# A change to a kernel

A Trainium2 kernel in raw Bass. Each change is traced through the code before it is run; then its result is given, and at the end why.

## The inputs

From the reference program:

~~~python
kernel_name = 'mk_adaln_ffn_d1_seqx_r8_2f0212'
~~~

The reference program's inputs, by name, type and shape:

~~~text
x: float32 [128, 32, 512]
itok_B_78_3631: int32 [128]
L0_cond_log_dt: float32 [32]
L0_cond_C: float32 [32, 64, 2]
L0_cond_log_A_real: float32 [32, 64]
L0_cond_A_imag: float32 [32, 64]
L0_cond_D: float32 [32]
L0_ffn_gate_w: float32 [1376, 512]
L0_ffn_up_w: float32 [1376, 512]
L0_ffn_down_w: float32 [512, 1376]
L0_ffn_gate_w_scale: float32 []
L0_ffn_up_w_scale: float32 []
L0_ffn_down_w_scale: float32 []
L0_ffn_gate_in_scale: float32 []
L0_ffn_up_in_scale: float32 []
L0_ffn_down_in_scale: float32 []
~~~

## The kernel

This version passes the check below. Parts that the changes do not touch are left out, as marked.

~~~python
from contextlib import ExitStack
import math
import numpy as np
import concourse.bass as bass
from concourse import mybir
F32 = mybir.dt.float32
F32R = mybir.dt.float32r
BF16 = mybir.dt.bfloat16
I32 = mybir.dt.int32
ALU = mybir.AluOpType
ACT = mybir.ActivationFunctionType
P = 128
B, C, L = 128, 32, 512
N = 64
I = 1376
HB = 4
NBLK = C // HB
TOK = HB * B
LB = L // P
CH = -(-I // P)
TAIL = I - (CH - 1) * P
PAIRS = (CH + 1) // 2
KA, KB = 16, 32
# ... lines 24 to 36 stand in the diff
LN2_LO = 0.6931471805599453 - LN2_HI
INV_2PI = 1.0 / (2 * math.pi)
PI2_1 = 6.28125
PI2_2 = 2 * math.pi - PI2_1
PI_IN = 3.1415925
def width(c):
    return P if c < CH - 1 else TAIL
# ... lines 44 to 51 stand in the diff
        def sem(name):
            return ctx.enter_context(nc.semaphore(name))
        def bank(name):
            return ctx.enter_context(nc.psum_tensor(name, [P, 512], F32))
        gate_ps = [bank(f"gate_ps{i}") for i in range(2)]
        up_ps = [bank(f"up_ps{i}") for i in range(2)]
        down_ps = [bank(f"down_ps{i}") for i in range(2)]
        y_ps = [bank(f"y_ps{i}") for i in range(2)]
        wg = sb("wg", [P, LB, I], BF16)
        wu = sb("wu", [P, LB, I], BF16)
        wd = sb("wd", [P, CH, L], BF16)
        prm = sb("prm", [P, 5 * C])
        cst = sb("cst", [P, M + 5 + LB])
        scl = sb("scl", [P, 6])
        dsk = sb("dsk", [1, C])
        leni = sb("leni", [P, B], I32)
# ... lines 68 to 90 stand in the diff
            flat = flat if flat.dtype == F32 else flat.bitcast(F32)
            return flat[:, C * lo:C * (lo + n)].rearrange("p (c m) -> p c m", m=n)
        ang, g1 = inside(xres[0], 0, M), inside(xres[0], M, KA)
# ... lines 94 to 100 stand in the diff
        conv_in = [sem(f"conv_in{i}") for i in range(2)]
        xres_in = [sem(f"xres_in{i}") for i in range(2)]
        chain = sem("chain")
        zeros_set, k_stored = sem("zeros_set"), [sem(f"k_stored{i}") for i in range(len(K_GROUPS))]
        toep_first = [sem(f"toep_first{h}") for h in range(HB)]
        parts_ready, decay_ready, gabs_ready = sem("parts_ready"), sem("decay_ready"), sem("gabs_ready")
        small_ang_ready, small_sin_ready = sem("small_ang_ready"), sem("small_sin_ready")
        ang_ready, sin_ready = sem("ang_ready"), sem("sin_ready")
# ... lines 109 to 123 stand in the diff
            if not (isinstance(v, int) and v <= 0):
                eng.wait_ge(s, v)
        def k_in_bank(i):
            hs = K_GROUPS[i]
            bank = (down_ps[0], down_ps[1], y_ps[1])[i]
            return (bank[0:KA, 0:len(hs) * KB].rearrange("p (h b) -> p h b", b=KB), slice(hs[0], hs[-1] + 1))
        block = ctx.enter_context(nc.Block())
        @block.sync
        def _(sp):
            sp.dma_start(prm[:], params).then_inc(params_in, 16)
            sp.dma_start(cst[:], consts).then_inc(consts_in, 16)
            sp.dma_start(scl[:], scales.partition_broadcast(P)).then_inc(scales_in, 16)
# ... lines 136 to 148 stand in the diff
                sp.dma_start(out[:, bass.ts(g, HB), :], xres[par][:]).then_inc(stored[par], 16)
# ... lines 150 to 171 stand in the diff
                at_least(sp, y_ready, HB * (g - 1))
                load_x_t(g, par)
                load_toep(g, par)
            def turn(g, par, half, conv):
                at_least(sp, out_done, EMPTY + HB * (g - 1))
# ... lines 177 to 184 stand in the diff
                turn(2 * j + 2, 0, j + 1, True)
                turn(2 * j + 3, 1, j + 1, True)
            turn(NBLK - 2, 0, NBLK // 2 - 1, False)
            turn(NBLK - 1, 1, NBLK // 2 - 1, False)
            sp.wait_ge(out_done, EMPTY + HB * (NBLK - 1))
            store(NBLK - 2, 0)
            for t in range(HB):
# ... lines 192 to 198 stand in the diff
            pool.dma_start(wg[:], wg_d).then_inc(weights_in, 16)
            pool.dma_start(wu[:], wu_d).then_inc(weights_in, 16)
            pool.dma_start(wd[:, 0:CH - 1, :],
                           wd_d[0:(CH - 1) * P, :].rearrange("(k p) n -> p k n", p=P)).then_inc(weights_in, 16)
            pool.dma_start(wd[0:TAIL, CH - 1, :], wd_d[(CH - 1) * P:I, :]).then_inc(weights_in, 16)
            count = [0]
            def link(ins):
                count[0] += 1
                ins.then_inc(pool_chain, 1)
                pool.wait_ge(pool_chain, count[0])
            gp = nc.gpsimd
            pool.wait_ge(decay_ready, 1)
            def s(i):
                return sm[:, i, :]
            link(gp.tensor_scalar(s(19), s(14), -87.0, None, ALU.max))
            link(gp.tensor_scalar(s(20), s(19), LOG2E, MAGIC, ALU.mult, ALU.add))
            link(gp.tensor_scalar(s(20), s(20), MAGIC, None, ALU.subtract))
            for ln2 in (LN2_HI, LN2_LO):
                link(gp.tensor_scalar(s(21), s(20), ln2, None, ALU.mult))
                link(gp.tensor_tensor(s(19), s(19), s(21), ALU.subtract))
            link(gp.tensor_scalar(s(22), s(19), 1.0 / math.factorial(7), None, ALU.mult))
            for d in range(6, 0, -1):
                link(gp.tensor_scalar(s(22), s(22), 1.0 / math.factorial(d), None, ALU.add))
                link(gp.tensor_tensor(s(22), s(22), s(19), ALU.mult))
            link(gp.tensor_scalar(s(23).bitcast(I32), s(20), 127.0, 2.0 ** 23, ALU.add, ALU.mult))
            link(gp.tensor_tensor(s(22), s(22), s(23), ALU.mult))
            link(gp.tensor_scalar(s(23), s(23), -1.0, None, ALU.add))
            link(gp.tensor_tensor(s(24), s(22), s(23), ALU.add))
            gp.tensor_scalar(s(25), s(24), 1.0, None, ALU.add)
            cr, ci, ai = (prm[:, i * C:(i + 1) * C] for i in (3, 4, 2))
            gp.tensor_tensor(s(34), ci, ai, ALU.mult)
            gp.tensor_tensor(s(35), cr, s(9), ALU.mult)
            gp.tensor_tensor(s(36), cr, ai, ALU.mult)
            link(gp.tensor_tensor(s(37), ci, s(9), ALU.mult))
            gp.tensor_tensor(s(34), s(34), s(35), ALU.subtract)
            link(gp.tensor_tensor(s(36), s(36), s(37), ALU.add))
            pool.wait_ge(norm_ready, 1)
            gp.tensor_tensor(s(34), s(34), s(32), ALU.mult)
            gp.tensor_tensor(s(36), s(36), s(32), ALU.mult).then_inc(parts_ready, 1)
            pool.wait_ge(dec_ready, 1)
            pool.wait_ge(sin_ready, 3)
# ... lines 240 to 286 stand in the diff
            nc.scalar.activation(dec, dec, ACT.Exp).then_inc(dec_ready, 1)
            act.wait_ge(small_ang_ready, 1)
            nc.scalar.activation(sm[:, 12:14, :], sm[:, 10:12, :], ACT.Sin).then_inc(small_sin_ready, 1)
            act.wait_ge(ang_ready, 2)
            nc.scalar.activation(gcos, ang[:, :, KB:], ACT.Abs).then_inc(gabs_ready, 1)
            nc.scalar.activation(gsin, ang[:, :, KB:], ACT.Sin).then_inc(sin_ready, 1)
# ... lines 293 to 332 stand in the diff
                    w = width(c)
                    at_least(act, gate_ready, n + 1)
                    at_least(act, prod_done, n - 1)
# ... lines 336 to 375 stand in the diff
            pe.wait_ge(g_ready, 1)
            for i, hs in enumerate(K_GROUPS):
                if hs[-1] >= C // 2:
                    pe.wait_ge(e2_ready, 2)
                for h in hs:
                    last = nc.tensor.matmul(k_in_bank(i)[0][:, h - hs[0]], g1[:, h], e2[:, h], start=True, stop=True)
                last.then_inc(k_ready, 1)
            pe.wait_ge(weights_in, 64)
            for n in range(WARM):
                last = nc.tensor.matmul(up_ps[n % 2][:], wg[:, 0, 0:P], wg[:, 0, 0:512], start=True, stop=True)
            last.then_inc(down_ready, READ)
            def conv(g, par, half, h, distances):
# ... lines 388 to 409 stand in the diff
                for s in range(HB * c, HB * (c + 1)):
                    t, k = divmod(s, CH)
                    w = width(k)
                    if t == 0:
                        at_least(pe, hq_ready, PAIRS * g + k // 2 + 1)
                    if k == 0:
                        at_least(pe, out_done, EMPTY + HB * g + t - 1)
                    mm = nc.tensor.matmul(down_ps[t % 2][:], hq[par][0:w, k, t * P:(t + 1) * P],
                                          wd[0:w, k, :], start=(k == 0), stop=(k == CH - 1))
                    if k == CH - 1:
# ... lines 420 to 426 stand in the diff
                        for k in range(LB):
                            mm = nc.tensor.matmul(ps[c][:, cols], wt[:, k, c * P:(c + 1) * P],
                                                  yq[0][:, version, k, cols], start=(k == 0), stop=(k == LB - 1))
                        if h == HB - 1:
                            mm.then_inc(ready, 1)
            def slots(g, par, half, down, ahead):
                for c in range(CH):
                    n = CH * g + c
                    b = (par + c) % 2
                    w = width(c)
                    if not (isinstance(n, int) and n < 2):
                        at_least(pe, silu_done, n - 1)
                        at_least(pe, prod_done, n - 1)
                        for lo, hi in (((0, HB - 1), (HB - 1, HB)) if c == 0 else ((0, HB),)):
                            if c == 0:
                                at_least(pe, yq_ready, HB * g + hi)
                            cols = slice(lo * B, hi * B)
                            for ps, wt, version, ready in ((gate_ps, wg, 0, gate_ready), (up_ps, wu, 1, up_ready)):
                                for k in range(LB):
                                    mm = nc.tensor.matmul(ps[b][0:w, cols], wt[:, k, c * P:c * P + w],
                                                          yq[par][:, version, k, cols], start=(k == 0), stop=(k == LB - 1))
                                if hi == HB:
                                    mm.then_inc(ready, 1)
                    for step, h, distances in CONV_PLAN.get(c, ()):
                        if step <= ahead:
                            conv(g + step, (par + step) % 2, half + (1 if step == 2 else par), h, distances)
# ... lines 453 to 460 stand in the diff
            by_channel(1)
            conv(1, 1, 0, 0, [0, 1, 3, 2])
            by_channel(2)
            by_channel(3)
            conv(1, 1, 0, 1, [0, 1, 3])
            slots(0, 0, 0, False, 2)
            with pe.Fori(0, (NBLK - 4) // 2) as j:
                slots(2 * j + 1, 1, j, True, 2)
                slots(2 * j + 2, 0, j + 1, True, 2)
            slots(NBLK - 3, 1, (NBLK - 3) // 2, True, 2)
            slots(NBLK - 2, 0, (NBLK - 2) // 2, True, 1)
            slots(NBLK - 1, 1, None, True, 0)
            last_banks = [y_ps[0], y_ps[1], down_ps[0], down_ps[1]]
            early = CH - 3
            for t, chunks in ((0, range(early)), (1, range(early)), (0, range(early, CH)), (1, range(early, CH)),
                              (2, range(CH)), (3, range(CH))):
                for k in chunks:
                    w = width(k)
                    if t == 0:
                        pe.wait_ge(hq_ready, PAIRS * (NBLK - 1) + k // 2 + 1)
                    if t >= 2 and k == 0:
                        pe.wait_ge(out_done, EMPTY + HB * (NBLK - 1) + t - 3)
                    mm = nc.tensor.matmul(last_banks[t][:], hq[1][0:w, k, t * P:(t + 1) * P],
                                          wd[0:w, k, :], start=(k == 0), stop=(k == CH - 1))
                    if k == CH - 1:
                        mm.then_inc(down_ready, 1)
        @block.vector
        def _(dve):
            v = nc.vector
            done = [0]
            def link(ins):
                done[0] += 1
                ins.then_inc(chain, 1)
                dve.wait_ge(chain, done[0])
            def s(i, n=1):
                return sm[:, i:i + n, :]
            def exp_parts(x, kf, r, q, two_k):
                link(v.tensor_scalar(x, x, -87.0, 88.0, ALU.max, ALU.min))
                link(v.tensor_scalar(kf, x, LOG2E, MAGIC, ALU.mult, ALU.add))
                link(v.tensor_scalar(kf, kf, MAGIC, None, ALU.subtract))
                link(v.scalar_tensor_tensor(r, kf, -LN2_HI, x, ALU.mult, ALU.add))
                link(v.scalar_tensor_tensor(r, kf, -LN2_LO, r, ALU.mult, ALU.add))
                link(v.tensor_scalar(q, r, 1.0 / math.factorial(7), None, ALU.mult))
                for d in range(6, 0, -1):
                    link(v.scalar_tensor_tensor(q, q, 1.0 / math.factorial(d), r, ALU.add, ALU.mult))
                link(v.tensor_scalar(two_k.bitcast(I32), kf, 127.0, 2.0 ** 23, ALU.add, ALU.mult))
            v.memset(fac[:], 0.0).then_inc(out_done, EMPTY)
# ... lines 508 to 510 left out
            link(v.scalar_tensor_tensor(s(8, 2), s(4, 2), 1.0, s(6, 2), ALU.add, ALU.mult))
# ... lines 512 to 514 left out
            def by_h(ap, m):
                return ap.rearrange("p o h -> p h o").broadcast_to([P, C, m])
            multipliers = cst[:, 0:M].rearrange("p (o m) -> p o m", o=1).broadcast_to([P, C, M])
# ... lines 518 to 523 left out
            ang_b, ang_a, turns_b, turns_a = ang[:, :, 0:KB], ang[:, :, KB:], turns[:, :, 0:KB], turns[:, :, KB:]
            v.tensor_scalar(turns_b, ang_b, INV_2PI, cst[:, M + 1:M + 2], ALU.mult, ALU.add)
            v.tensor_scalar(turns_a, ang_a, INV_2PI, MAGIC, ALU.mult, ALU.add)
            v.tensor_tensor(s(32), s(32), s(33), ALU.add)
            link(v.tensor_scalar(s(17, 2), s(15, 2), INV_2PI, MAGIC, ALU.mult, ALU.add))
            v.reciprocal(s(32), s(32)).then_inc(norm_ready, 1)
            v.tensor_scalar(turns_b, turns_b, MAGIC, MAGIC, ALU.add, ALU.subtract)
            v.tensor_scalar(turns_a, turns_a, MAGIC, None, ALU.subtract)
            link(v.tensor_scalar(s(17, 2), s(17, 2), MAGIC, None, ALU.subtract))
            v.scalar_tensor_tensor(ang, turns, -PI2_1, ang, ALU.mult, ALU.add)
            link(v.scalar_tensor_tensor(s(10, 2), s(17, 2), -PI2_1, s(15, 2), ALU.mult, ALU.add))
            v.scalar_tensor_tensor(ang, turns, -PI2_2, ang, ALU.mult, ALU.add)
            link(v.scalar_tensor_tensor(s(10, 2), s(17, 2), -PI2_2, s(10, 2), ALU.mult, ALU.add))
# ... lines 537 to 544 left out
            link(v.tensor_tensor(s(26), s(26), s(24), ALU.add))
# ... lines 546 to 548 left out
            link(v.tensor_tensor(s(30), s(36), s(26), ALU.mult))
            v.tensor_tensor(sm[0:N, 38, :], sm[0:N, 28, :], sm[0:N, 29, :], ALU.add)
            v.tensor_tensor(sm[0:N, 39, :], sm[0:N, 30, :], sm[0:N, 31, :], ALU.subtract)
            v.tensor_tensor(sm[N:P, 38, :], sm[N:P, 30, :], sm[N:P, 31, :], ALU.subtract)
            link(v.scalar_tensor_tensor(sm[N:P, 39, :], sm[N:P, 28, :], -1.0, sm[N:P, 29, :], ALU.mult, ALU.subtract))
            dve.wait_ge(dec_ready, 1)
            dve.wait_ge(sin_ready, 2)
            v.tensor_tensor(g1, gcos, by_h(s(38), KA), ALU.mult)
            link(v.tensor_tensor(g2, gsin, by_h(s(39), KA), ALU.mult))
            link(v.tensor_tensor(g1, g1, g2, ALU.add))
            v.tensor_tensor(g1, g1, dec[:, :, KB:], ALU.mult).then_inc(g_ready, 1)
            dve.wait_ge(scales_in, 48)
            for i in range(len(K_GROUPS)):
                dve.wait_ge(k_ready, i + 1)
# ... lines 563 to 571 stand in the diff
                return scl[:, i:i + 1]
# ... lines 573 to 584 stand in the diff
            last.then_inc(scales_ready, 1)
            dve.wait_ge(scales_ready, 1)
            def mask_y(g, h):
                m = HB * g + h
                q = h % 2
                at_least(dve, y_ready, m + 1)
# ... lines 591 to 632 stand in the diff
                at_least(dve, down_ready, READ + HB * g + t + 1)
                v.scalar_tensor_tensor(xres[par][:, t, :], (ps or down_ps[t % 2])[:], f(S_DOWN), xres[par][:, t, :],
                                       ALU.mult, ALU.add).then_inc(out_done, 1)
# ... lines 636 to 685 stand in the diff
                slots(2 * j + 2, 0, j, False, 2)
# ... lines 687 to 692 stand in the diff
    7: [(2, 0, [0])], 8: [(2, 0, [1, 3])], 9: [(2, 0, [2]), (2, 1, [0])], 10: [(2, 1, [1, 3])],
# ... lines 694 to 705 stand in the diff
    t[:, 0:KB] = np.arange(KB)
    t[:, KB:M] = KB * np.arange(KA)
    phase = np.where(np.arange(P) < N, math.pi / 2, 0.0)
    t[:, M] = phase
    t[:, M + 1] = phase / (2 * math.pi)
    t[:, M + 2] = PI_IN - phase
    t[:, M + 3] = -PI_IN - phase
    t[:, M + 4] = math.pi / 2
    t[:, M + 5:] = np.arange(P)[:, None] + P * np.arange(LB)[None, :]
    return t
def kernel(**inputs):
    import concourse.bacc as bacc
    from concourse.bass_utils import run_bass_kernel_spmd
    a = {k: np.asarray(v) for k, v in inputs.items()}
    x = a["x"]
    xt = x.transpose(1, 2, 0).reshape(NBLK, HB, LB, P, B)[:, :, :, ::-1, :]
    xt = xt.transpose(0, 3, 1, 2, 4).reshape(NBLK, P, HB, L)
    def both(z):
        return np.concatenate([z.T, z.T], axis=0)
    params = np.concatenate([
        np.broadcast_to(a["L0_cond_log_dt"][None, :], (P, C)), both(a["L0_cond_log_A_real"]),
# ... lines 727 to 729 left out
    def by_k(w):
        return w.T.reshape(LB, P, I).transpose(1, 0, 2)
    arrays = {
        "in_xT": xt, "in_x": x, "in_length": a["itok_B_78_3631"], "in_params": params, "in_consts": trig_constants(),
        "in_D": a["L0_cond_D"].reshape(1, C), "in_scales": scales,
# ... lines 735 to 738 left out
    args = [nc.dram_tensor(k, z.shape, mybir.dt.from_np(z.dtype), kind="ExternalInput").ap() for k, z in arrays.items()]
    args.append(nc.dram_tensor("out", (B, C, L), F32, kind="ExternalOutput").ap())
# ... lines 741 to 743 left out
~~~

## The check

Each version is built for the chip and then run in the instruction-level simulator with its race detector on. The run must end, and the outputs must be finite and agree with the reference within bounds. A version can fail by a data race, a semaphore race, a deadlock, NaN or inf, wrong values, a read of memory that it has not written, or a refusal by the build. The simulator fills memory that was never written with NaN and refuses most reads of bytes that still belong to an earlier tile. The race detector takes semaphore waits and drains, with what follows from them, as order. Queue order serves between TensorE's matmuls and transposes, except in the row-tile case below; on another engine it does not order a compute instruction's write after an earlier compute instruction's read, whatever the distance. It also counts as data races, when nothing orders them, two engines on one PSUM bank and 32-partition quadrant, reads included; two matmuls from different row tiles of one tiling mode into one bank and quadrant; and two Pool instructions in which different Q7 cores both read or both write the same 16 partitions, the cores being counted from each operand's start partition. A wait on an engine's compute instruction covers its earlier compute instructions. Most reads of SBUF or PSUM bytes last written under another tensor's name are refused, padding included.

## Change 1, to the kernel above

~~~diff
--- before.py
+++ after.py
@@ -24,13 +24,14 @@
 M = KB + KA
 PADK = P - 1
 ROW = 640
-FP8_MAX = 448.0
 K_GROUPS = [range(0, 4), range(4, 16), range(16, 32)]
 WARM = 14
 READ = 1
 EMPTY = 2
 UP20 = 2.0 ** 20
-FLOOR = 1.5 * 2.0 ** 14
+DOWN20 = 2.0 ** -20
+FLOOR = 1.5 * 2.0 ** -6
+TOP = 448.0 * 2.0 ** -20
 MAGIC = 1.5 * 2.0 ** 23
 LOG2E = 1.4426950408889634
 LN2_HI = 0.693145751953125
@@ -44,8 +45,8 @@
 def pair_rows(e):
     return (P, 2) if e < PAIRS - 1 else (TAIL, 1)
 def adaln_ffn_kernel(nc, xT, xn, length, params, consts, dskip, scales, wg_d, wu_d, wd_d, out):
-    kpad = nc.dram_tensor("kpad_scratch", (2, C, ROW), F32, kind="Internal")
-    toep_d = [bass.AP(kpad, i * C * ROW, [[HB * ROW, NBLK], [1, P], [ROW, HB], [1, L]]) for i in range(2)]
+    kpad = nc.dram_tensor("kpad_scratch", (C, ROW), F32, kind="Internal")
+    toep_d = bass.AP(kpad, 0, [[HB * ROW, NBLK], [1, P], [ROW, HB], [1, L]])
     with ExitStack() as ctx:
         def sb(name, shape, dt=F32):
             return ctx.enter_context(nc.sbuf_tensor(name, shape, dt))
@@ -68,23 +69,21 @@
         lenf = sb("lenf", [P, B])
         mask = sb("mask", [P, LB, B])
         fac = sb("fac", [P, 10])
-        R_GATE, R_UP, S_GATE, S_UP, S_DOWN, R_DOWN, T_UP, R_GATE20, R_UP20 = range(9)
+        R_GATE, R_UP, S_GATE, S_UP, S_DOWN, R_DOWN, T_UP, D_GATE, D_UP = range(9)
         sm = sb("sm", [P, 40, C])
         zrow = sb("zrow", [C, P])
-        toep = [sb(f"toep{i}", [P, 2, HB, L]) for i in range(2)]
-        xhi = [sb(f"xhi{i}", [P, L], F32R) for i in range(2)]
-        xlo = [sb(f"xlo{i}", [P, L], F32R) for i in range(2)]
+        toep = [sb(f"toep{i}", [P, HB, L]) for i in range(2)]
         xt = [sb(f"xt{i}", [P, HB, L]) for i in range(2)]
         xres = [sb(f"xres{i}", [P, HB, L]) for i in range(2)]
         ym = [sb(f"ym{i}", [P, L]) for i in range(2)]
         yv = [sb(f"yv{i}", [P, 2, L]) for i in range(2)]
         yc = [sb(f"yc{i}", [P, 2, L]) for i in range(2)]
-        yt = sb("yt", [P, 2, L])
+        yt = [sb(f"yt{i}", [P, 2, L]) for i in range(2)]
         yq = [sb(f"yq{i}", [P, 2, LB, TOK], BF16) for i in range(2)]
         sil = [sb(f"sil{i}", [P, TOK]) for i in range(2)]
         hv = [sb(f"hv{i}", [P, 2, TOK]) for i in range(2)]
         hc = [sb(f"hc{i}", [P, 2, TOK]) for i in range(2)]
-        ht = sb("ht", [P, 2, TOK])
+        ht = [sb(f"ht{i}", [P, 2, TOK]) for i in range(2)]
         hq = [sb(f"hq{i}", [P, CH, TOK], BF16) for i in range(2)]
         def inside(tile, lo, n):
             flat = tile[:].rearrange("p a b -> p (a b)")
@@ -94,7 +93,7 @@
         turns, g2 = inside(xres[1], 0, M), inside(xres[1], M, KA)
         dec, e2 = inside(hq[0], 0, M), inside(hq[0], M, KB)
         esin, gcos, gsin = inside(hq[1], 0, KB), inside(hq[1], KB, KA), inside(hq[1], KB + KA, KA)
-        krow = [inside(hc[i], 0, KB)[0:KA] for i in range(2)]
+        krow = inside(hc[0], 0, KB)[0:KA]
         params_in, consts_in, scales_in = sem("params_in"), sem("consts_in"), sem("scales_in")
         weights_in = sem("weights_in")
         xt_in = [sem(f"xt_in{i}") for i in range(2)]
@@ -109,15 +108,12 @@
         dec_arg_ready, dec_ready, norm_ready = sem("dec_arg_ready"), sem("dec_ready"), sem("norm_ready")
         pool_chain = sem("pool_chain")
         e2_ready, g_ready, scales_ready = sem("e2_ready"), sem("g_ready"), sem("scales_ready")
-        k_ready, skip_added, khi_ready, klo_ready = (
-            sem("k_ready"), sem("skip_added"), sem("khi_ready"), sem("klo_ready"))
+        k_ready, skip_added, k_copied = sem("k_ready"), sem("skip_added"), sem("k_copied")
         gate_ready, up_ready, silu_done = sem("gate_ready"), sem("up_ready"), sem("silu_done")
-        prod_done, clip_done, abs_ready = sem("prod_done"), sem("clip_done"), sem("abs_ready")
-        t_done, hq_ready = sem("t_done"), sem("hq_ready")
+        prod_done, abs_ready = sem("prod_done"), sem("abs_ready")
+        t_done, hr_done, hq_ready = sem("t_done"), sem("hr_done"), sem("hq_ready")
         y_ready, ym_done, yscaled = sem("y_ready"), sem("ym_done"), sem("yscaled")
-        ymagic_done, yt_done, yq_ready = sem("ymagic_done"), sem("yt_done"), sem("yq_ready")
-        yq_first = sem("yq_first")
-        xhi_ready, xlo_ready, xlo_dve = sem("xhi_ready"), sem("xlo_ready"), sem("xlo_dve")
+        yt_done, yr_done, yq_ready = sem("yt_done"), sem("yr_done"), sem("yq_ready")
         down_ready, out_done = sem("down_ready"), sem("out_done")
         stored = [sem(f"stored{i}") for i in range(2)]
         def at_least(eng, s, v):
@@ -136,13 +132,11 @@
             sp.dma_start(leni[:], length.partition_broadcast(P)).then_inc(scales_in, 16)
             sp.dma_start(dsk[:], dskip).then_inc(scales_in, 16)
             sp.wait_ge(zeros_set, 1)
-            for i in range(2):
-                sp.dma_start(bass.AP(kpad, i * C * ROW, [[ROW, C], [1, PADK]]), zrow[:, 0:PADK]).then_inc(stored[i], 16)
+            sp.dma_start(bass.AP(kpad, 0, [[ROW, C], [1, PADK]]), zrow[:, 0:PADK]).then_inc(stored[0], 16)
             def load_x_t(g, par):
                 sp.dma_start(xt[par][:], xT[g]).then_inc(xt_in[par], 16)
             def load_toep(g, par):
-                for i in range(2):
-                    sp.dma_start(toep[par][:, i], toep_d[i][g]).then_inc(conv_in[par], 16)
+                sp.dma_start(toep[par][:], toep_d[g]).then_inc(conv_in[par], 16)
             def load_res(g, par):
                 sp.dma_start(xres[par][:], xn[:, bass.ts(g, HB), :]).then_inc(xres_in[par], 16)
             def store(g, par):
@@ -150,22 +144,19 @@
             load_x_t(0, 0)
             load_x_t(1, 1)
             sp.wait_ge(stored[0], 16)
-            sp.wait_ge(stored[1], 16)
             def store_k(b):
                 lo, n = K_GROUPS[b][0], len(K_GROUPS[b])
-                for i in range(2):
-                    sp.wait_ge((khi_ready, klo_ready)[i], b + 1)
-                    sp.dma_start(bass.AP(kpad, (i * C + lo) * ROW + PADK, [[KB, KA], [ROW, n], [1, KB]]),
-                                 krow[i][:, lo:lo + n, :]).then_inc(k_stored[b], 16)
+                sp.wait_ge(k_copied, b + 1)
+                sp.dma_start(bass.AP(kpad, lo * ROW + PADK, [[KB, KA], [ROW, n], [1, KB]]),
+                             krow[:, lo:lo + n, :]).then_inc(k_stored[b], 16)
             store_k(0)
-            sp.wait_ge(k_stored[0], 32)
+            sp.wait_ge(k_stored[0], 16)
             for h in range(HB):
-                for i in range(2):
-                    sp.dma_start(toep[0][:, i, h], toep_d[i][0, :, h]).then_inc(toep_first[h], 16)
+                sp.dma_start(toep[0][:, h], toep_d[0, :, h]).then_inc(toep_first[h], 16)
             store_k(1)
             store_k(2)
             load_res(0, 0)
-            sp.wait_ge(k_stored[1], 32)
+            sp.wait_ge(k_stored[1], 16)
             load_toep(1, 1)
             load_res(1, 1)
             def next_conv(g, par):
@@ -177,8 +168,9 @@
                 store(g - 2, par)
                 if conv:
                     next_conv(g + 2, par)
-                at_least(sp, stored[par], 16 * (half + 1))
+                at_least(sp, stored[par], 16 * (half + 1 - par))
                 load_res(g, par)
+            sp.wait_ge(k_stored[2], 16)
             next_conv(2, 0)
             next_conv(3, 1)
             with sp.Fori(0, (NBLK - 4) // 2) as j:
@@ -192,7 +184,7 @@
                 sp.wait_ge(out_done, EMPTY + HB * (NBLK - 1) + t + 1)
                 sp.dma_start(out[:, HB * (NBLK - 1) + t, :], xres[1][:, t, :]).then_inc(stored[1], 16)
             sp.wait_ge(stored[0], 16 * (NBLK // 2 + 1))
-            sp.wait_ge(stored[1], 16 * (NBLK // 2 + HB))
+            sp.wait_ge(stored[1], 16 * (NBLK // 2 - 1 + HB))
         @block.gpsimd
         def _(pool):
             nc.gpsimd.memset(zrow[:], 0.0).then_inc(zeros_set, 1)
@@ -240,47 +232,6 @@
             for i in range(2):
                 hs = slice(i * C // 2, (i + 1) * C // 2)
                 gp.tensor_tensor(e2[:, hs], esin[:, hs], dec[:, hs, 0:KB], ALU.mult).then_inc(e2_ready, 1)
-            def low_part(g, par, h):
-                m = HB * g + h
-                at_least(pool, xhi_ready, m + 1)
-                nc.gpsimd.tensor_tensor(xlo[h % 2][:], xt[par][:, h, :], xhi[h % 2][:].bitcast(F32),
-                                        ALU.subtract).then_inc(xlo_ready, 1)
-            def round_y(g, par, h, versions=2):
-                m = HB * g + h
-                q = h % 2
-                n = versions
-                at_least(pool, ymagic_done, m + 1)
-                at_least(pool, yq_ready, m)
-                nc.gpsimd.tensor_tensor(yt[:, 0:n], yv[q][:, 0:n], yc[q][:, 0:n], ALU.add).then_inc(yt_done, 1)
-                at_least(pool, yt_done, m + 1)
-                at_least(pool, up_ready, CH * (g - 1))
-                nc.gpsimd.tensor_tensor(
-                    yq[par][:, 0:n, :, h * B:(h + 1) * B],
-                    yt[:, 0:n].rearrange("p v (k b) -> p v k b", k=LB),
-                    yc[q][:, 0:n].rearrange("p v (k b) -> p v k b", k=LB), ALU.subtract).then_inc(yq_ready, 1)
-            def turn(g, par, ahead):
-                low_part(g, par, 3)
-                round_y(g, par, 0)
-                round_y(g, par, 1)
-                if ahead:
-                    low_part(g + 1, 1 - par, 0)
-                round_y(g, par, 2)
-                round_y(g, par, 3)
-                if ahead:
-                    low_part(g + 1, 1 - par, 2)
-            low_part(0, 0, 0)
-            low_part(0, 0, 1)
-            low_part(0, 0, 2)
-            low_part(0, 0, 3)
-            for h in range(HB):
-                round_y(0, 0, h, 1)
-            low_part(1, 1, 2)
-            turn(1, 1, True)
-            with pool.Fori(0, (NBLK - 4) // 2) as j:
-                turn(2 * j + 2, 0, True)
-                turn(2 * j + 3, 1, True)
-            turn(NBLK - 2, 0, True)
-            turn(NBLK - 1, 1, False)
         @block.scalar
         def _(act):
             act.wait_ge(dec_arg_ready, 1)
@@ -293,40 +244,30 @@
             act.wait_ge(gabs_ready, 1)
             nc.scalar.activation(gcos, gcos, ACT.Sin, bias=cst[:, M + 4:M + 5], scale=-1.0).then_inc(sin_ready, 1)
             nc.scalar.activation(esin, ang[:, :, 0:KB], ACT.Sin, bias=cst[:, M:M + 1]).then_inc(sin_ready, 1)
-            def high_part(g, par, half, h):
-                m = HB * g + h
-                if h == 0:
-                    at_least(act, xt_in[par], 16 * (half + 1))
-                at_least(act, y_ready, m - 1)
-                nc.scalar.copy(xhi[h % 2][:], xt[par][:, h, :]).then_inc(xhi_ready, 1)
-            high_part(0, 0, 0, 0)
-            high_part(0, 0, 0, 1)
             for i in range(len(K_GROUPS)):
                 act.wait_ge(skip_added, i + 1)
                 k_all, hs = k_in_bank(i)
-                nc.scalar.copy(krow[0][:, hs, :].bitcast(F32R), k_all).then_inc(khi_ready, 1)
+                nc.scalar.copy(krow[:, hs, :], k_all).then_inc(k_copied, 1)
             def scale_y(g, h):
                 m = HB * g + h
                 q = h % 2
                 at_least(act, ym_done, m + 1)
                 at_least(act, yt_done, m - 1)
-                if isinstance(m, int) and 2 <= m < 2 + HB:
-                    act.wait_ge(yq_first, m - 1)
-                nc.scalar.activation(yv[q][:, 0, :], ym[q][:], ACT.Copy, scale=fac[:, R_GATE:R_GATE + 1])
-                nc.scalar.activation(yv[q][:, 1, :], ym[q][:], ACT.Copy, scale=fac[:, R_UP:R_UP + 1])
+                nc.scalar.activation(yv[q][:, 0, :], ym[q][:], ACT.Copy, scale=fac[:, D_GATE:D_GATE + 1])
+                nc.scalar.activation(yv[q][:, 1, :], ym[q][:], ACT.Copy, scale=fac[:, D_UP:D_UP + 1])
             def magnitude_y(g, h):
                 m = HB * g + h
                 q = h % 2
-                at_least(act, yq_ready, m - 1)
-                nc.scalar.activation(yc[q][:, 0, :], ym[q][:], ACT.Abs, scale=fac[:, R_GATE20:R_GATE20 + 1])
+                at_least(act, yr_done, m - 1)
+                nc.scalar.activation(yc[q][:, 0, :], ym[q][:], ACT.Abs, scale=fac[:, R_GATE:R_GATE + 1])
                 nc.scalar.activation(yc[q][:, 1, :], ym[q][:], ACT.Abs,
-                                     scale=fac[:, R_UP20:R_UP20 + 1]).then_inc(yscaled, 1)
-            def abs_prod(m, e):
-                w, n = pair_rows(e)
-                at_least(act, clip_done, m + 1)
-                at_least(act, hq_ready, m - 1)
-                nc.scalar.activation(hc[e % 2][0:w, 0:n], hv[e % 2][0:w, 0:n], ACT.Abs, scale=UP20).then_inc(abs_ready, 1)
-            def slots(g, par, half, first, ahead):
+                                     scale=fac[:, R_UP:R_UP + 1]).then_inc(yscaled, 1)
+            def abs_prod(m, e, n):
+                w, k = pair_rows(e)
+                at_least(act, prod_done, n)
+                at_least(act, hr_done, m - 1)
+                nc.scalar.activation(hc[e % 2][0:w, 0:k], hv[e % 2][0:w, 0:k], ACT.Abs, scale=UP20).then_inc(abs_ready, 1)
+            def slots(g, par, first, ahead):
                 for c in range(CH):
                     n = CH * g + c
                     b = (par + c) % 2
@@ -336,40 +277,29 @@
                     nc.scalar.activation(sil[b][0:w, :], gate_ps[b][0:w, :], ACT.Silu,
                                          scale=fac[0:w, S_GATE:S_GATE + 1]).then_inc(silu_done, 1)
                     if c and c % 2 == 0:
-                        abs_prod(PAIRS * g + c // 2 - 1, c // 2 - 1)
+                        abs_prod(PAIRS * g + c // 2 - 1, c // 2 - 1, n)
                     elif c == 0 and not first:
-                        abs_prod(PAIRS * g - 1, PAIRS - 1)
-                    if c in SPLIT_PLAN and SPLIT_PLAN[c][0] <= ahead:
-                        step, h = SPLIT_PLAN[c]
-                        high_part(g + step, (par + step) % 2, half + (1 if step == 2 else par), h)
+                        abs_prod(PAIRS * g - 1, PAIRS - 1, n)
                     if ahead and c in MAGNITUDE_PLAN:
                         magnitude_y(g + 1, MAGNITUDE_PLAN[c][1])
                     if ahead and c in SCALE_PLAN:
                         scale_y(g + 1, SCALE_PLAN[c][1])
             act.wait_ge(scales_ready, 1)
-            high_part(0, 0, 0, 2)
-            scale_y(0, 0)
-            magnitude_y(0, 0)
-            high_part(0, 0, 0, 3)
-            for stored_k in k_stored:
-                act.wait_ge(stored_k, 32)
-            scale_y(0, 1)
-            magnitude_y(0, 1)
-            high_part(1, 1, 0, 0)
-            scale_y(0, 2)
-            magnitude_y(0, 2)
-            high_part(1, 1, 0, 1)
-            scale_y(0, 3)
-            magnitude_y(0, 3)
-            high_part(1, 1, 0, 2)
-            slots(0, 0, 0, True, 2)
+            act.wait_ge(k_stored[0], 16)
+            for h in range(HB):
+                scale_y(0, h)
+                magnitude_y(0, h)
+                if h == 0:
+                    for stored_k in k_stored:
+                        act.wait_ge(stored_k, 16)
+            slots(0, 0, True, 2)
             with act.Fori(0, (NBLK - 4) // 2) as j:
-                slots(2 * j + 1, 1, j, False, 2)
-                slots(2 * j + 2, 0, j + 1, False, 2)
-            slots(NBLK - 3, 1, (NBLK - 3) // 2, False, 2)
-            slots(NBLK - 2, 0, (NBLK - 2) // 2, False, 1)
-            slots(NBLK - 1, 1, None, False, 0)
-            abs_prod(PAIRS * NBLK - 1, PAIRS - 1)
+                slots(2 * j + 1, 1, False, 2)
+                slots(2 * j + 2, 0, False, 2)
+            slots(NBLK - 3, 1, False, 2)
+            slots(NBLK - 2, 0, False, 1)
+            slots(NBLK - 1, 1, False, 0)
+            abs_prod(PAIRS * NBLK - 1, PAIRS - 1, CH * NBLK)
         @block.tensor
         def _(pe):
             pe.wait_ge(e2_ready, 1)
@@ -388,22 +318,15 @@
                 m = HB * g + h
                 if distances[0] == 0:
                     if isinstance(m, int) and m < HB:
-                        pe.wait_ge(toep_first[h], 32)
+                        pe.wait_ge(toep_first[h], 16)
                     elif h == 0:
-                        at_least(pe, conv_in[par], 32 * (half + par))
+                        at_least(pe, conv_in[par], 16 * (half + par))
+                    if h == 0:
+                        at_least(pe, xt_in[par], 16 * (half + 1))
                     at_least(pe, ym_done, m - 1)
-                    if isinstance(g, int) and g == 0:
-                        pe.wait_ge(xlo_ready, h + 1)
-                    elif h == 1 or (isinstance(g, int) and g == 1 and h == 0):
-                        at_least(pe, xlo_dve, g + h)
-                    else:
-                        at_least(pe, xlo_ready, 3 * g + (1, 0, 2, 3)[h])
                 for d in distances:
-                    for part, x in ((0, xhi), (0, xlo), (1, xhi)):
-                        last = nc.tensor.matmul(y_ps[h % 2][:, d * P:L],
-                                                toep[par][:, part, h, d * P:(d + 1) * P].bitcast(F32R),
-                                                x[h % 2][:, 0:L - d * P], start=(d == 0 and part == 0 and x is xhi),
-                                                stop=(d == 2 and part == 1))
+                    last = nc.tensor.matmul(y_ps[h % 2][:, d * P:L], toep[par][:, h, d * P:(d + 1) * P],
+                                            xt[par][:, h, 0:L - d * P], start=(d == 0), stop=(d == 2))
                 if d == 2:
                     last.then_inc(y_ready, 1)
             def down_part(g, par, c):
@@ -420,7 +343,6 @@
                         mm.then_inc(down_ready, 1)
             def by_channel(h):
                 pe.wait_ge(yq_ready, h + 1)
-                pe.wait_ge(yq_first, h + 1)
                 cols = slice(h * B, (h + 1) * B)
                 for c in range(2):
                     for ps, wt, version, ready in ((gate_ps, wg, 0, gate_ready), (up_ps, wu, 1, up_ready)):
@@ -453,8 +375,7 @@
                     if down:
                         down_part(g - 1, 1 - par, c)
             conv(0, 0, 0, 0, [0, 1, 3, 2])
-            pe.wait_ge(khi_ready, len(K_GROUPS))
-            pe.wait_ge(klo_ready, len(K_GROUPS))
+            pe.wait_ge(k_copied, len(K_GROUPS))
             for h in range(1, HB):
                 conv(0, 0, 0, h, [0, 1, 3, 2])
             by_channel(0)
@@ -563,9 +484,6 @@
                 k_all, hs = k_in_bank(i)
                 k0 = k_all[0:1, :, 0]
                 v.tensor_tensor(k0, k0, dsk[:, hs], ALU.add).then_inc(skip_added, 1)
-                dve.wait_ge(khi_ready, i + 1)
-                v.tensor_tensor(krow[1][:, hs, :].bitcast(F32R), k_all, krow[0][:, hs, :],
-                                ALU.subtract).then_inc(klo_ready, 1)
             def f(i):
                 return fac[:, i:i + 1]
             def sc(i):
@@ -573,12 +491,12 @@
             v.reciprocal(f(R_GATE), sc(0))
             v.reciprocal(f(R_UP), sc(1))
             v.reciprocal(f(R_DOWN), sc(2))
-            v.tensor_tensor(f(S_GATE), sc(0), sc(3), ALU.mult)
+            v.scalar_tensor_tensor(f(S_GATE), sc(0), UP20, sc(3), ALU.mult, ALU.mult)
             v.tensor_tensor(f(T_UP), sc(1), sc(4), ALU.mult)
-            link(v.tensor_tensor(f(S_DOWN), sc(2), sc(5), ALU.mult))
+            link(v.scalar_tensor_tensor(f(S_DOWN), sc(2), UP20, sc(5), ALU.mult, ALU.mult))
             v.tensor_tensor(f(S_UP), f(T_UP), f(R_DOWN), ALU.mult)
-            v.tensor_scalar(f(R_GATE20), f(R_GATE), UP20, None, ALU.mult)
-            link(v.tensor_scalar(f(R_UP20), f(R_UP), UP20, None, ALU.mult))
+            v.tensor_scalar(f(D_GATE), f(R_GATE), DOWN20, None, ALU.mult)
+            link(v.tensor_scalar(f(D_UP), f(R_UP), DOWN20, None, ALU.mult))
             link(v.tensor_copy(lenf[:], leni[:]))
             for k in range(LB):
                 last = v.tensor_scalar(mask[:, k, :], lenf[:], cst[:, M + 5 + k:M + 6 + k], None, ALU.is_gt)
@@ -591,42 +509,50 @@
                 at_least(dve, yscaled, m - 1)
                 v.tensor_tensor(ym[q][:], y_ps[q][:], mask[:].rearrange("p k b -> p (k b)"),
                                 ALU.mult).then_inc(ym_done, 1)
-            def magic_y(g, h):
+            def sum_y(g, h):
                 m = HB * g + h
                 q = h % 2
                 at_least(dve, yscaled, m + 1)
-                v.tensor_scalar(yv[q][:], yv[q][:], FP8_MAX, -FP8_MAX, ALU.min, ALU.max)
-                v.tensor_scalar(yc[q][:], yc[q][:], FLOOR, FP8_MAX * UP20, ALU.max, ALU.min).then_inc(ymagic_done, 1)
-            def first_up(h):
+                v.scalar_tensor_tensor(yt[q][:], yc[q][:], FLOOR, yv[q][:], ALU.max, ALU.add).then_inc(yt_done, 1)
+            def yq_of(par, h):
+                return yq[par][:, :, :, h * B:(h + 1) * B].rearrange("p v k b -> p (v k) b")
+            def round_y(g, par, h):
+                m = HB * g + h
                 q = h % 2
-                dve.wait_ge(ymagic_done, h + 1)
-                link(v.tensor_tensor(ht[:, 0], yv[q][:, 1], yc[q][:, 1], ALU.add))
-                v.tensor_tensor(yq[0][:, 1, :, h * B:(h + 1) * B], ht[:, 0].rearrange("p (k b) -> p k b", k=LB),
-                                yc[q][:, 1].rearrange("p (k b) -> p k b", k=LB), ALU.subtract).then_inc(yq_first, 1)
-            def product(n, par, c):
+                at_least(dve, yt_done, m + 1)
+                at_least(dve, up_ready, CH * (g - 1))
+                v.scalar_tensor_tensor(yq_of(par, h), yc[q][:].rearrange("p v (k b) -> p (v k) b", k=LB), FLOOR,
+                                       yt[q][:].rearrange("p v (k b) -> p (v k) b", k=LB), ALU.max, ALU.subtract,
+                                       reverse1=True).then_inc(yr_done, 1)
+            def clip_y(g, par, h):
+                at_least(dve, yr_done, HB * g + h + 1)
+                v.tensor_scalar(yq_of(par, h), yq_of(par, h), TOP, -TOP, ALU.min, ALU.max).then_inc(yq_ready, 1)
+            def product(n, m, par, c):
                 b, w = (par + c) % 2, width(c)
                 at_least(dve, silu_done, n + 1)
                 at_least(dve, up_ready, n + 1)
+                if c % 2 == 0:
+                    at_least(dve, t_done, m - 1)
                 v.scalar_tensor_tensor(hv[c // 2 % 2][0:w, c % 2], up_ps[b][0:w, :], fac[0:w, S_UP:S_UP + 1],
                                        sil[b][0:w, :], ALU.mult, ALU.mult).then_inc(prod_done, 1)
-            def clip(n, e):
-                w, k = pair_rows(e)
-                at_least(dve, prod_done, n + 1)
-                v.tensor_scalar(hv[e % 2][0:w, 0:k], hv[e % 2][0:w, 0:k], FP8_MAX, -FP8_MAX,
-                                ALU.min, ALU.max).then_inc(clip_done, 1)
             def rounded_sum(m, e):
                 w, k = pair_rows(e)
                 at_least(dve, abs_ready, m + 1)
-                at_least(dve, hq_ready, m)
-                v.scalar_tensor_tensor(ht[0:w, 0:k], hc[e % 2][0:w, 0:k], FLOOR, hv[e % 2][0:w, 0:k],
+                at_least(dve, hr_done, m - 1)
+                v.scalar_tensor_tensor(ht[e % 2][0:w, 0:k], hc[e % 2][0:w, 0:k], FLOOR, hv[e % 2][0:w, 0:k],
                                        ALU.max, ALU.add).then_inc(t_done, 1)
             def rounded(m, g, par, e):
                 w, k = pair_rows(e)
                 at_least(dve, t_done, m + 1)
                 if e == 0:
                     at_least(dve, down_ready, READ + HB * (g - 1))
-                v.scalar_tensor_tensor(hq[par][0:w, 2 * e:2 * e + k, :], hc[e % 2][0:w, 0:k], FLOOR, ht[0:w, 0:k],
-                                       ALU.max, ALU.subtract, reverse1=True).then_inc(hq_ready, 1)
+                v.scalar_tensor_tensor(hq[par][0:w, 2 * e:2 * e + k, :], hc[e % 2][0:w, 0:k], FLOOR,
+                                       ht[e % 2][0:w, 0:k], ALU.max, ALU.subtract, reverse1=True).then_inc(hr_done, 1)
+            def clip(m, par, e):
+                w, k = pair_rows(e)
+                at_least(dve, hr_done, m + 1)
+                part = hq[par][0:w, 2 * e:2 * e + k, :]
+                v.tensor_scalar(part, part, TOP, -TOP, ALU.min, ALU.max).then_inc(hq_ready, 1)
             def residual(g, par, half, t, ps=None):
                 if t == 0:
                     at_least(dve, xres_in[par], 16 * (half + 1))
@@ -636,50 +562,42 @@
             def slots(g, par, prev_half, first, ahead):
                 for c in range(CH):
                     n = CH * g + c
-                    e, m = c // 2, PAIRS * g + c // 2
-                    product(n, par, c)
+                    m = PAIRS * g + c // 2
+                    product(n, m, par, c)
+                    if c % 2 == 0 and c:
+                        rounded_sum(m - 1, c // 2 - 1)
                     if c == 0 and not first:
                         rounded_sum(m - 1, PAIRS - 1)
+                        rounded(m - 2, g - 1, 1 - par, PAIRS - 2)
+                    if c == 1 and not first:
                         rounded(m - 1, g - 1, 1 - par, PAIRS - 1)
-                    final = not ahead and c == CH - 1
-                    if final:
-                        clip(n, e)
-                    if c and c % 2 == 0:
-                        rounded_sum(m - 1, e - 1)
-                    if (c % 2 or c == CH - 1) and not final:
-                        clip(n, e)
-                    if (c % 2 and e) or c == CH - 1:
-                        rounded(m - 1, g, par, e - 1)
-                    if final:
-                        rounded_sum(m, e)
-                        rounded(m, g, par, e)
                     if c in MASK_PLAN and MASK_PLAN[c][0] <= ahead:
                         mask_y(g + MASK_PLAN[c][0], MASK_PLAN[c][1])
-                    if ahead and c in MAGIC_PLAN:
-                        magic_y(g + 1, MAGIC_PLAN[c][1])
-                    if c == LOW_SLOT and ahead == 2:
-                        low_part(g + 2, par, 1)
+                    if c == 1 and not first:
+                        clip(m - 2, 1 - par, PAIRS - 2)
+                        clip(m - 1, 1 - par, PAIRS - 1)
+                    if c % 2 and c > 1:
+                        rounded(m - 1, g, par, c // 2 - 1)
+                    if ahead and c in SUM_PLAN:
+                        sum_y(g + 1, SUM_PLAN[c])
+                    if c >= 4 and c % 2 == 0:
+                        clip(m - 2, par, c // 2 - 2)
+                    if ahead and c in ROUND_PLAN:
+                        round_y(g + 1, 1 - par, ROUND_PLAN[c])
                     if not first and c in OUT_SLOTS:
                         residual(g - 1, 1 - par, prev_half, OUT_SLOTS.index(c))
-            def low_part(g, par, h):
-                at_least(dve, xhi_ready, HB * g + h + 1)
-                v.tensor_tensor(xlo[h][:], xt[par][:, h, :], xhi[h][:].bitcast(F32),
-                                ALU.subtract).then_inc(xlo_dve, 1)
+                    if ahead and c in CLIP_PLAN:
+                        clip_y(g + 1, 1 - par, CLIP_PLAN[c])
             mask_y(0, 0)
             mask_y(0, 1)
-            magic_y(0, 0)
-            first_up(0)
-            mask_y(0, 2)
-            magic_y(0, 1)
-            mask_y(0, 3)
-            first_up(1)
-            low_part(1, 1, 0)
-            magic_y(0, 2)
-            first_up(2)
-            magic_y(0, 3)
-            low_part(1, 1, 1)
-            first_up(3)
-            mask_y(1, 0)
+            for h in range(HB):
+                sum_y(0, h)
+                if h + 2 < HB:
+                    mask_y(0, h + 2)
+                round_y(0, 0, h)
+                if h + 2 == HB:
+                    mask_y(1, 0)
+                clip_y(0, 0, h)
             slots(0, 0, None, True, 2)
             with dve.Fori(0, (NBLK - 4) // 2) as j:
                 slots(2 * j + 1, 1, j, False, 2)
@@ -687,6 +605,12 @@
             slots(NBLK - 3, 1, NBLK // 2 - 2, False, 2)
             slots(NBLK - 2, 0, NBLK // 2 - 2, False, 1)
             slots(NBLK - 1, 1, NBLK // 2 - 1, False, 0)
+            last = PAIRS * NBLK - 1
+            rounded(last - 1, NBLK - 1, 1, PAIRS - 2)
+            rounded_sum(last, PAIRS - 1)
+            clip(last - 1, 1, PAIRS - 2)
+            rounded(last, NBLK - 1, 1, PAIRS - 1)
+            clip(last, 1, PAIRS - 1)
             for t in range(HB):
                 residual(NBLK - 1, 1, NBLK // 2 - 1, t, (y_ps[0], y_ps[1], down_ps[0], down_ps[1])[t])
 CONV_PLAN = {
@@ -694,12 +618,12 @@
     0: [(1, 1, [2])], 1: [(1, 2, [0])], 2: [(1, 2, [1, 3])], 3: [(1, 2, [2]), (1, 3, [0])],
     4: [(1, 3, [1, 3])], 5: [(1, 3, [2])],
 }
-SPLIT_PLAN = {4: (2, 0), 6: (2, 1), 10: (2, 2), 1: (1, 3)}
 MASK_PLAN = {9: (2, 0), 0: (1, 1), 3: (1, 2), 5: (1, 3)}
 SCALE_PLAN = {0: (1, 0), 1: (1, 1), 4: (1, 2), 6: (1, 3)}
 MAGNITUDE_PLAN = {1: (1, 0), 2: (1, 1), 5: (1, 2), 7: (1, 3)}
-MAGIC_PLAN = {1: (1, 0), 2: (1, 1), 5: (1, 2), 7: (1, 3)}
-LOW_SLOT = 7
+SUM_PLAN = {2: 0, 3: 1, 6: 2, 8: 3}
+ROUND_PLAN = {3: 0, 4: 1, 7: 2, 9: 3}
+CLIP_PLAN = {3: 0, 4: 1, 7: 2, 9: 3}
 OUT_SLOTS = [3, 6, 8, 10]
 def trig_constants():
     t = np.zeros((P, M + 5 + LB), np.float32)
~~~

### Trace

1. Hunks in order.
- Constants: `FP8_MAX` goes; `DOWN20`, `TOP` appear; `FLOOR` becomes 1.5·2^-6.
- `kpad` and `toep_d` lose the high/low dimension.
- SBUF: `toep` halves, `xhi`/`xlo` go, `yt`/`ht` become pairs, `krow` is one view in `hc[0]`.
- Semaphores: `k_copied`, `yr_done`, `hr_done` are new; `khi/klo`, `clip_done`, `ymagic_done`, `yq_first`, `xhi/xlo` go.
- SP: one zero DMA, single loads and stores, new counts on `stored`, `conv_in`, `k_stored`.
- Pool: block work removed.
- ACT: no `high_part`; `scale_y` and `magnitude_y` have new factors, `magnitude_y` and `abs_prod` new waits.
- PE: `conv` is one fp32 matmul per distance and waits `xt_in` itself.
- DVE: `sum_y`, `round_y`, `clip_y`, and a re-staged `rounded_sum`, `rounded`, `clip`.
- Plans: `SUM_PLAN`, `ROUND_PLAN`, `CLIP_PLAN`.

2. Sizes: CH = 11, TAIL = 96, PAIRS = 6, NBLK = 8. SBUF shrinks by 16 KiB for `toep` and 8 KiB for `xhi`/`xlo` per partition, and grows 4 KiB each for `yt` and `ht`. Space closes. `krow` takes 32·32 = 1024 floats, exactly `hc[0]`.

3. DRAM extents. `toep_d` reads at most p + l = 127 + 511 = 638 in a 640 row. Zeros fill 0..126 and k fills 127..638. SP waits `stored[0]` 16 for the zeros, `k_stored[0]` for channels 0..3 and `k_stored[1]` for block 1. Block 2 and later follow `sp.wait_ge(k_stored[2], 16)`. Every read byte is written first.

4. Are the `stored` counts right? `stored[0]` gets 16 from zeros, `stored[1]` none. `16 * (half + 1 - par)`: g=2 gives 32 (zeros, store 0); g=3 gives 16 (store 1); g=6 gives 64 (zeros and three stores); g=7 gives 48 (stores 1, 3, 5). The ends are 80 = 16 + 4·16 and 112 = (3+4)·16. All match.

5. PE input counts. g=1: `conv_in[1]` 16·(0+1), one load; `xt_in[1]` 16. g=2: half 1, par 0 gives 16 and 32. g=4: 32 and 48. g=7, called from slots(5, half 2): half 3 gives 64 and 64, for loads 1, 3, 5, 7. SP reloads `xt` and `toep` only after `y_ready >= 4(g-1)`. PE is now their sole reader, so that wait covers the overwrite.

6. Is the fp32 conv legal and complete? Both operands are F32; the moving size is at most 512 columns, which the Trainium skill's tensor engine page allows for all dtypes. The start matmul, d=0, writes all 512 columns; d = 1, 3, 2 accumulate on sub-ranges without it. Each bank holds one group: `y_ps[h%2]` is reused after `ym_done >= m-1`, meaning mask m-2 has read it.

7. k banks. DVE adds the skip to bank i and ACT copies it after `skip_added`. With the `khi_ready` wait gone, DVE may touch bank i+1 while ACT reads bank i; `down_ps[0]`, `down_ps[1]`, `y_ps[1]` differ. PE enters `y_ps[1]` only after `k_copied` 3, and conv h=0 uses `y_ps[0]`. ACT overwrites `hc[0]` only in `slots`, after all `k_stored` waits. `load_res(0,0)` overwrites `g1`, but `store_k(2)` waited `k_copied` 3, hence `k_ready`. No race.

8. Arithmetic. Formerly v plus max(|v|·2^20, 1.5·2^14); now v·2^-20 plus max(|v|, 1.5·2^-6), the same sum scaled by 2^-20. Clipping afterward at `TOP` = 448·2^-20 gives the old saturation, since 448 is on the grid and rounding is monotone. Four significant bits fit bf16 exactly. Gate accumulators carry 2^-20, undone by `UP20` in `S_GATE`. `S_UP` keeps 2^-20, so `hv` is h·2^-20, `hc` uses `UP20`, and `S_DOWN` restores it. `D_GATE` and `D_UP` read R factors after the S_DOWN `link`. Values hold.

9. The y chain, write after read on DVE. Does `sum_y` m overwrite `yt[q]` while `round_y` m-2 reads it? It has no direct `yr_done` wait. It waits `yscaled >= m+1`, and the magnitude that raises it waited `yr_done >= m-1`. Closed transitively. `yv` is rewritten after `yt_done >= m-1`, `yc` after `yr_done >= m-1`, `ym` after `yscaled >= m-1`. `round_y` for block g waits `up_ready >= 11(g-1)`, which ends reads of block g-2; `clip_y` waits its own `yr_done`, and PE waits `yq_ready`, raised by the clip alone.

10. The h chain. `abs_prod` at c=2 waits `prod_done >= 11g+2` (products 0 and 1); at c=0, 11g. It rewrites `hc` after `hr_done >= m-1`, which is rounded m-2. `product` at even c waits `t_done >= m-1`; `rounded_sum` m-2 had waited `abs_ready`, so both readers of `hv` are done. `ht[e%2]` is guarded by `hr_done >= m-1`; PAIRS is even, so parities continue.

11. Trips. Block g: rounded_sum at c = 2, 4, 6, 8, 10 for e 0..4; rounded at 3, 5, 7, 9 for e 0..3; clip at 4, 6, 8, 10 for e 0..3. Next block: c=0 does rounded_sum e5, rounded e4; c=1 rounded e5, clips 4 and 5. Each stage runs 6 times in pair order. The tail after block 7 (last = 47) does rounded 46, sum 47, clip 46, rounded 47, clip 47; ACT's final `abs_prod` waits 88 products and `hr_done >= 46`. Complete.

12. Is hq safe? rounded e=0 waits `down_ready >= READ + 4(g-1)`, the end of the down matmuls of block g-2. Block 0 skips it; the aliases `dec` and `e2` were last read before `k_ready`, which DVE waited. PE down at c=2 needs pairs 4 and 5, clipped in DVE slot 1, which needs only PE slots 0 and 1.

13. Deadlock, steady trip. DVE mask(1,1) at slot 0 takes PE's slot-0 conv; ACT scale h1 is slot 1. mask h2 at 3 precedes scale at 4; mask h3 at 5 precedes scale at 6. Magnitudes 1, 2, 5, 7 precede sums 2, 3, 6, 8; magnitude h2 at 5 needs round h0 at 3, and h3 at 7 needs round h1 at 4. Residuals at 3, 6, 8, 10 follow downs finished in PE slots 2, 5, 8, 10. ACT's abs at c=2 needs product 1 and rounded e4 from DVE slot 0. No edge points forward.

14. Prologue. DVE's mask_y(1,0) waits `y_ready` 5, from conv(1,1,0,0), which follows by_channel(1) and needs `yq_ready` 2. clip_y(0,1) comes before that mask; by_channel(2) needs clip_y(0,2), after it. conv(1,..,1) needs `ym_done` 4, given by mask(0,3). ACT's magnitude(0,2) needs `yr_done` 1. No cycle.

15. End banks. Final down matmuls write `y_ps` after PE's wait on block 7's yq, hence after its masks. t=2 waits `out_done` 29, covering residual (6,2) from `down_ps[0]`. In-place bf16 clips name identical input and output in SBUF, so no partial overlap arises.

16. No fault is found. The riskiest new access is `sum_y` writing `yt[q]` after `round_y` read it on the same engine, closed by `at_least(act, yr_done, m - 1)` inside `magnitude_y` with `at_least(dve, yscaled, m + 1)`. The residual risk is in the few left-out lines, should they use a removed name. The forecast is a pass.

Verdict before the run: it passes the check (chance of passing: 90 in 100).

### Result

The version passed the check. It also gave the right result on a Trainium2 chip.

## Why change 1 passed

A near version failed with a data race:

~~~text
RaceCondition: Single-core race (core 0)
WRITE(hv0) without proper synchronization with prior op READ(hv0) which is DVE instruction #126, but this WRITE is only synchronized with DVE instructions through #124.
Prior Instruction I-2544 : DVE TensorScalarPtr wait:S[abs_ready]>=5 out=[dt.float32@ht0_set:[[1024, 128], [1, 1024]]] in=[dt.float32@hc0_set:[[1024, 128], [1, 1024]], 0.0234375, dt.float32@hv0_set:[[1024, 128], [1, 1024]]] op0=AluOpType.max reverse0=False op1=AluOpType.add reverse1=False apply_transpose=False is_tensor_scalar_addr=False is_scalar_tensor_tensor=True is_tensor_tensor_scan=False negate_second_output=False  update:S[t_done]++1
[cut]
~~~

From that version to this one (the hunks that bear on the fault; 4 others are left out):

~~~diff
--- before.py
+++ after.py
@@ -528,8 +528,10 @@
                 at_least(dve, yr_done, HB * g + h + 1)
                 v.tensor_scalar(yq_of(par, h), yq_of(par, h), TOP, -TOP, ALU.min, ALU.max).then_inc(yq_ready, 1)
-            def product(n, par, c):
+            def product(n, m, par, c):
                 b, w = (par + c) % 2, width(c)
                 at_least(dve, silu_done, n + 1)
                 at_least(dve, up_ready, n + 1)
+                if c % 2 == 0:
+                    at_least(dve, t_done, m - 1)
                 v.scalar_tensor_tensor(hv[c // 2 % 2][0:w, c % 2], up_ps[b][0:w, :], fac[0:w, S_UP:S_UP + 1],
                                        sil[b][0:w, :], ALU.mult, ALU.mult).then_inc(prod_done, 1)
@@ -561,5 +564,5 @@
                     n = CH * g + c
                     m = PAIRS * g + c // 2
-                    product(n, par, c)
+                    product(n, m, par, c)
                     if c % 2 == 0 and c:
                         rounded_sum(m - 1, c // 2 - 1)
~~~

The place that breaks most easily is the reuse of `hv`. `rounded_sum` reads a pair's `hv` in the first slot of the next pair, and `product` writes the same buffer again two pairs after it was filled, from the same engine. Before the change `rounded` of pair 4, with its own `t_done` wait, ran in slot 10 and stood between the two; now it runs in slot 0 of the next block, after `product`. The line that holds it is `at_least(dve, t_done, m - 1)`, taken in `product` when `c % 2 == 0`.

The near version lacks it. Its message names the reader: a DVE instruction with wait `abs_ready>=5`, writing `ht0` and reading `hc0` and `hv0`. That is `rounded_sum` of pair 4, run in slot 10 of block 0. The unordered WRITE(hv0) is likely the `product` of pair 6, slot 0 of block 1. Its own waits, `silu_done` and `up_ready`, do not reach that reader; the message says they cover DVE only through #124, while the read is #126. In the passing version m = 6 gives `t_done >= 5`, exactly sums 0 to 4.

The rule is the check's: queue order on DVE does not order a write after an earlier read. The message applies it.

The `hr_done` wait in `rounded_sum` is not what decides. In the passing version `abs_prod` already waits `hr_done >= m - 1` before raising `abs_ready`, so `ht` is covered, and the message is about `hv`.

The trace in hindsight. Step 10 decided it: it names the `t_done >= m-1` wait in `product` and adds that the sum had waited `abs_ready`, so ACT's read of `hv` is covered too. The near version's message confirms that this wait is needed. 

Step 16 ranked `yt[q]` as the riskiest access; its closure through `yr_done` and `yscaled` is sound, but the near run shows the `hv` reuse failing once its wait is missing. The pass settles step 16's doubt about left-out lines that might use a removed name, and step 8's arithmetic as far as the check's bounds go. The separate run on the chip gave the right result.

To carry over. When a stage moves later on the same DVE queue, check whether its wait was what ordered an earlier read before the next write of a double-buffered tile. If so, the write needs ahead of it a wait that covers the last reader, directly or through another engine, or an explicit drain; here it is the writer's own wait on a semaphore which the last reader raises, with the count worked out for the first reuse across a block boundary.
